# A change to a kernel

A Trainium2 kernel in raw Bass. Each change is traced through the code before it is run; then its result is given, and at the end why.

## The inputs

The reference program's inputs, by name, type and shape:

~~~text
x: float32 [16, 128, 160, 160]
L0_conv_proj_w: float32 [64, 128]
L0_conv_dw1_w3: float32 [64, 1, 3, 3]
L0_conv_dw1_b3: float32 [64]
L0_conv_dw1_w5: float32 [64, 1, 5, 5]
L0_conv_dw1_b5: float32 [64]
L0_conv_dw2_w7: float32 [64, 1, 7, 7]
L0_conv_dw2_b7: float32 [64]
L0_conv_dw2_w9: float32 [64, 1, 9, 9]
L0_conv_dw2_b9: float32 [64]
L0_conv_dw2_w11: float32 [64, 1, 11, 11]
L0_conv_dw2_b11: float32 [64]
L0_conv_att1_w: float32 [2, 64]
L0_conv_att1_b: float32 [2]
L0_conv_att2_w: float32 [3, 64]
L0_conv_att2_b: float32 [3]
L0_conv_sp_w: float32 [2, 2, 7, 7]
L0_conv_sp_b: float32 [2]
~~~

## The kernel

This version passes the check below. Parts that the changes do not touch are left out, as marked.

~~~python
from contextlib import ExitStack
import concourse.bass as bass
from concourse import mybir
ALU = mybir.AluOpType
ACT = mybir.ActivationFunctionType
AX = mybir.AxisListType
F32 = mybir.dt.float32
I32 = mybir.dt.int32
H = W = 160
PIX = H * W
C, C2 = 128, 64
K1 = (3, 5)
K2 = (7, 9, 11)
Q1 = 4
RIN1, ROUT1 = 32, 28
NB1 = 6
T1 = W // Q1
TO1 = T1 + 1
N1 = NB1 * TO1
J1 = 11
WB1 = 8 * RIN1
G = 4
NG = C2 // G
# ... lines 24 to 29 left out
RR, CC = 6, 10
PB = RR * CC
BR, BK = 9, 6
NPHS = (5, 4)
SL = 270
SLO = 243
TY, TJ = 23, 20
WS2 = 360
SHIFTS = ((0, 0), (-1, 0), (1, 0), (0, 1), (-1, 1), (1, 1))
NT = 27
NU2 = 5
ROWS2 = 18
# ... lines 42 to 52 stand in the diff
    with ctx:
        def sb(name, shape, dt=F32):
            return ctx.enter_context(nc.sbuf_tensor(name, shape, dt))
        def sem(name):
            return ctx.enter_context(nc.semaphore(name))
        def dram(name, shape, dt=F32):
            return nc.dram_tensor(name, shape, dt).ap()
        pad1_d = dram("pad1_d", (2 * C2 * J1, 64))
        padsp_d = dram("padsp_d", (28, 128))
# ... lines 62 to 68 stand in the diff
        strip_d = dram("strip_d", (3, BK, 54, 30 * C2))
        map1_d = dram("map1_d", (B, 2, 168, W))
        map2_d = dram("map2_d", (B, 2, 168, W))
        gate_d = dram("gate_d", (B, 168, W))
        X = sb("X", [128, NB1, TO1, C2])
        L = sb("L", [128, SL * C2])
        RX = sb("RX", [128, 15680])
        RA, RE, RO, RS = RX[:, 0:5120], RX[:, 5120:10240], RX[:, 10240:15360], RX[:, 15360:15680]
        xsb = [t.rearrange("p (i w) -> p i w", w=W) for t in (RE, RO)]
        w2t = [RA[:, 720 * j:720 * j + 720].rearrange("p (c z) -> p c z", c=2) for j in range(4)]
        binf = [RA[:, 2880 + 1080 * q:2880 + 1080 * q + 1080] for q in range(2)]
        xc = [RA[:, 512 * q:512 * q + 512] for q in range(XCR)]
# ... lines 81 to 91 stand in the diff
        Lc = L[:, :].rearrange("p (n c) -> p n c", c=C2)
# ... lines 93 to 101 stand in the diff
        wn1 = sb("wn1", [C2, 34])
        projt = sb("projt", [C, C2])
        a1t = sb("a1t", [C2, 2])
# ... lines 105 to 109 left out
        bias1 = sb("bias1", [128, C2])
# ... lines 111 to 119 left out
        tab2 = L[0:C2, 0:3 * TJ * TY * CC].rearrange("p (v j y u) -> p v j y u", v=3, j=TJ, y=TY)
        pad2 = L[0:C2, 13800:13800 + 3 * TY * 29].rearrange("p (v y z) -> p v y z", v=3, y=TY)
        pad1 = L[0:C2, 15801:15801 + 2 * J1 * 64].rearrange("p (v j z) -> p v j z", v=2, j=J1)
        padsp = RA[0:1, 0:28 * 128].rearrange("p (r z) -> p r z", z=128)
        btile = RA[0:C2, 3584:3584 + 3 * WS2].rearrange("p (v z) -> p v z", v=3)
        spw = RA[0:1, 4664:4664 + 196]
        wnat = RS[0:C2, 0:285]
        psA = [ctx.enter_context(nc.psum_tensor(f"psA{i}", [128, 512], F32)) for i in range(2)]
        psB = [ctx.enter_context(nc.psum_tensor(f"psB{i}", [128, 512], F32)) for i in range(2)]
        psC = [ctx.enter_context(nc.psum_tensor(f"psC{i}", [128, 512], F32)) for i in range(4)]
        waits_met = sem("waits_met")
        s_wnat = sem("s_wnat")
# ... lines 132 to 141 stand in the diff
        psum_set = sem("psum_set")
        ident_zero = sem("ident_zero")
# ... lines 144 to 156 left out
        idx_moved = sem("idx_moved")
# ... lines 158 to 164 stand in the diff
        nat1_ready = sem("nat1_ready")
        map1_stored = sem("map1_stored")
        att1_stored = sem("att1_stored")
# ... lines 168 to 182 left out
        sig_done = sem("sig_done")
        gate_sum = sem("gate_sum")
        gate_stored = sem("gate_stored")
        g1_loaded = sem("g1_loaded")
# ... lines 187 to 192 left out
        f2_add = sem("f2_add")
# ... lines 194 to 196 left out
        xa_loaded = [sem(f"xa_loaded{i}") for i in range(3)]
        pr_ready = sem("pr_ready")
        f1_mm = sem("f1_mm")
        f1_add = sem("f1_add")
# ... lines 201 to 206 stand in the diff
                return
            eng.wait_ge(s, value)
        def wait_alone(eng, s, value):
            if isinstance(value, int) and value <= 0:
                return
            eng.wait_ge(s, value)
            eng.sem_inc(waits_met)
        def repeat(eng, lo, hi, body, written=0):
            for i in range(lo, min(lo + written, hi)):
                body(i)
            if lo + written < hi:
                with eng.Fori(lo + written, hi) as i:
                    body(i)
        class Turn:
            def __init__(self, s):
                fixed = isinstance(s, int)
# ... lines 223 to 229 stand in the diff
        def samples(eng, body):
            for s in range(4):
# ... lines 232 to 238 stand in the diff
        def view(ap, offset, dims):
# ... lines 240 to 245 stand in the diff
            return X2[u % 2] * m + (32 * (u // 2 + 1) if u < 4 else 80)
# ... lines 247 to 250 left out
        def _(sp):
            with nc.allow_non_contiguous_dma(reason="small weights, once"):
# ... lines 253 to 264 left out
                for v in range(2):
                    sp.dma_start(b1n[:, v:v + 1], bass.AP(b1[v].tensor, 0, [[1, C2], [1, 1]])).then_inc(s_wnat, 16)
                for v in range(3):
                    sp.dma_start(b2n[:, v:v + 1], bass.AP(b2[v].tensor, 0, [[1, C2], [1, 1]])).then_inc(s_wnat, 16)
                sp.dma_start(attb[:, 0:2], bass.AP(att1_b.tensor, 0, [[2, 1], [1, 2]])).then_inc(s_wnat, 16)
                sp.dma_start(attb[:, 2:5], bass.AP(att2_b.tensor, 0, [[3, 1], [1, 3]])).then_inc(s_wnat, 16)
# ... lines 271 to 290 stand in the diff
                        src = bass.AP(tab2_d.tensor, (v * C2 * TJ + CC * dc) * TY * CC + (5 - rr) * CC,
                                      [[TY * CC, CC], [TJ * TY * CC, C2], [1, 180]])
                        sp.dma_start(w2_d[v, CC * rr:CC * rr + CC, :, 180 * dc:180 * dc + 180], src).then_inc(s_tables, 16)
            def store_map2(m):
                for mm in range(2):
# ... lines 296 to 302 stand in the diff
                                         bass.AP(map1_d.tensor, m * (2 * 168 * W) + k * 168 * W, [[W, 48], [SPB * W, 4], [1, W]])
                                         ).then_inc(min_loaded, 16)
                    for cg in range(2):
                        for k in range(3):
                            n = 10 if (cg, k) == (1, 2) else 30
                            dst = bass.AP(map2_d.tensor, m * (2 * 168 * W) + (mm * 168 + 3) * W + 90 * cg + 30 * k,
                                          [[18 * W, BR], [W, 18], [1, n]])
                            src = Mt[k:NT:3, mm, 540 * cg:540 * cg + 540].rearrange("p (r j) -> p r j", j=30)[:, :, 0:n]
# ... lines 311 to 346 left out
            def store_att1(s):
                wait_alone(sp, conv1_evac, 32 * (s + 1))
                for b in range(NB1):
                    n = min(ROUT1, H - ROUT1 * b)
                    for k in range(Q1):
                        t0, j = (1 if k < 2 else 0), (k + 2) % 4
                        dst = bass.AP(nat_d.tensor, s * (PIX * C2) + (ROUT1 * b * W + j) * C2, [[W * C2, n], [Q1 * C2, T1], [1, C2]])
                        sp.dma_start(dst, X[32 * k:32 * k + n, b, t0:t0 + T1, :]).then_inc(att1_stored, 16)
# ... lines 355 to 361 stand in the diff
                        d0 = p * BK * 54 * 1920 + p0 * 1920
                        f0 = s * (PIX * C2) + (p + 3 * p0) * W * C2
                        for do, fo, strips, run in ((54 * 1920, 15 * C2, 4, 1920), (15 * C2, 0, 1, 960), (5 * 54 * 1920, 135 * C2, 1, 1600)):
                            mid = [[54 * 1920, strips]] if strips > 1 else []
                            mid2 = [[1920, strips]] if strips > 1 else []
                            sp.dma_start(bass.AP(strip_d.tensor, d0 + do, [[1920, n]] + mid + [[1, run]]),
                                         bass.AP(nat_d.tensor, f0 + fo, [[3 * W * C2, n]] + mid2 + [[1, run]])).then_inc(strip_stored, 16)
            def load_g1(m):
                wait_alone(sp, pr_ready, 16 * m)
                sp.dma_start(G1[:, :, :, :].rearrange("p u r j -> p (u r) j"),
                             bass.AP(gate_d.tensor, m * (168 * W), [[10, PX1], [800, 32], [1, 10]])).then_inc(g1_loaded, 16)
            def turn(t):
                s, m = t.s, t.m
                if t.two:
                    store_map2(m)
                    load_maps(m)
                    load_gate(m)
# ... lines 379 to 384 stand in the diff
                        store_xf(m, u)
                        if t.conv2:
# ... lines 387 to 392 left out
                elif t.conv2:
                    sp.wait_ge(s_ones, 1)
                    wait_alone(sp, strip_stored, SST * s)
                    for bc in range(BK):
# ... lines 397 to 435 stand in the diff
                    wait_alone(pool, conv1_mm, 32 * s)
                    wait_alone(pool, out2_stored[0], X2[0] * (s - 2))
                elif b == 1:
                    wait_alone(pool, out2_stored[1], X2[1] * (s - 2))
                    for q in range(3):
                        wait_alone(pool, out1_stored[q], 32 * XA[q] * (s - 3))
# ... lines 442 to 447 left out
            def zero_rows(s, b):
                jb = s * NB1 + b
                if b == 0:
                    wait_alone(pool, conv1_mm, 32 * s)
# ... lines 452 to 455 left out
                rows = slice(0, 2) if b == 0 else slice(H - (ROUT1 * b - 2), RIN1)
                nc.gpsimd.memset(xsb[b % 2][:, rows, :], 0.0).then_inc(x_zeroed, 1)
# ... lines 458 to 473 stand in the diff
            def store_map1(s):
                wait_alone(pool, nat1_ready, s + 1)
                for m in range(2):
                    v = nat1[64 + 32 * m:64 + 32 * m + 28, :].rearrange("p (b w) -> p b w", w=W)
                    d = map1_d[s, m, 3:3 + 140, :].rearrange("(b i) w -> i b w", i=ROUT1)
# ... lines 479 to 526 stand in the diff
                    wait_alone(pool, w2_doubled, 32 * k + 4)
                if t.next:
# ... lines 529 to 539 stand in the diff
            samples(pool, turn)
# ... lines 541 to 557 stand in the diff
                nc.scalar.activation(xc[f % XCR], psA[f % 2][:, :], ACT.Identity).then_inc(xc_ready, 1)
            def evac_proj(s, f, n):
                b, k = divmod(f, NF)
                act.wait_ge(turn_mm, n + 1)
                dst = X[:, b, 0:T1, :].rearrange("p (v t) c -> p t v c", v=2)[:, 4 * k:4 * k + 4, :, :]
                nc.scalar.activation(dst, psB[f % 2][:, :].rearrange("p (t v c) -> p t v c", t=4, v=2),
                                     ACT.Identity).then_inc(proj_evac, 1)
# ... lines 565 to 571 stand in the diff
                for f in range(1, NFS):
# ... lines 573 to 589 stand in the diff
                for hf in range(2):
# ... lines 591 to 594 left out
                    ins.then_inc(sig_done, 1)
# ... lines 596 to 610 left out
            def turn(t):
# ... lines 612 to 614 left out
                if t.two:
                    sigmoids(m)
                if t.new:
# ... lines 618 to 640 stand in the diff
                        last = 2 if t.new else 1
# ... lines 642 to 662 left out
        def _(pe):
# ... lines 664 to 709 left out
            def route(t):
# ... lines 711 to 719 left out
                for n, (o, m, rhs) in enumerate(((32, 2, a1t), (40, 3, a2t), (48, 3, a2t))):
                    ins = nc.tensor.matmul(psA[0][0:1, o:o + m], pooled[:, n:n + 1], rhs[:, :], start=True, stop=True)
# ... lines 722 to 740 stand in the diff
                wait_alone(pe, min_steps, 3 * (m + 1))
                for kw in range(7):
                    ins = nc.tensor.matmul(psB[hf][0:104, 0:320], wsp[0:112, kw, 0:104], minc[0:112, 2 * hf:2 * hf + 2, kw:kw + W],
                                           start=(kw == 0), stop=(kw == 6))
                ins.then_inc(sp_mm, 1)
            def turn_gate(m):
                wait_alone(pe, sig_done, 2 * (m + 1))
# ... lines 748 to 764 left out
            def finish1(n, u):
                pe.wait_ge(pr_ready, 16 * n + u + 1)
                for hb in range(2):
# ... lines 768 to 774 stand in the diff
                wait_alone(pe, bin_ready, 16 * k + g + 1)
                src = binf[q].rearrange("p (c f k b) -> p c f k b", c=G, f=5, k=BK)
                for p in range(2):
                    wait_alone(pe, w2_doubled, 32 * k + 4 * h + 2 * q + p + 1)
                    wait_alone(pe, conv2_evac, k * 32 + 2 * g + p - 1)
                    for ch in range(2):
                        for n, (dr, dc) in enumerate(SHIFTS):
                            a, b = max(0, -dr), min(BR, BR - dr)
                            z = 180 * dc + 60 * (1 - dr)
                            for r in range(2):
                                nf = NPHS[r]
                                for cg in range(2):
                                    kk = 3 - (dc if cg == 1 else 0)
                                    o = psC[2 * p + r][64 * cg:64 * cg + PB, ch * nf * 27:(ch + 1) * nf * 27].rearrange(
                                        "p (f k b) -> p f k b", f=nf, k=3)
                                    rows = slice(64 * r, 64 * r + PB + 1)
                                    ins = nc.tensor.matmul(o[:, :, 0:kk, a:b], w2t[2 * q + p][rows, ch, z:z + PB],
                                                           src[rows, 2 * p + ch, 0:nf, 3 * cg + dc:3 * cg + dc + kk, a + dr:b + dr],
                                                           start=(n == 0), stop=(n == 5), skip_group_check=True)
                    ins.then_inc(conv2_mm, 1)
            def turn(t):
# ... lines 796 to 801 left out
                else:
# ... lines 803 to 816 stand in the diff
                                if halves == 0 and pieces > 0:
                                    wait_alone(pe, g2_ready, m + 1)
                                if pieces == 0:
                                    wait_alone(pe, sig_done, 2 * (m + 1))
# ... lines 821 to 830 left out
                if t.conv2:
                    if isinstance(s, int) and s == 1:
                        pe.wait_ge(psum_set, 1)
                    wait_alone(pe, map2_evac, 6 * (s - 1))
# ... lines 835 to 841 stand in the diff
            for t in psC:
                ins = nc.vector.memset(t[:, :], 1.0)
            ins.then_inc(psum_set, 1)
            dve.wait_ge(s_memset, 1)
# ... lines 846 to 952 left out
            def spread1(s):
                dve.wait_ge(red1_steps, s + 1)
                wait_alone(dve, map1_stored, 64 * s)
                for m in range(2):
                    a = M1[:, m, :].rearrange("p (b t) -> p b t", t=TO1)
                    d = nat1[64 + 32 * m:64 + 32 * m + ROUT1, :].rearrange("p (b t k) -> p b t k", b=NB1, k=Q1)
                    for k in range(Q1):
# ... lines 960 to 973 stand in the diff
            def spread2(m):
# ... lines 975 to 1018 left out
            def finish2(m, u):
# ... lines 1020 to 1022 left out
                for t9 in range(9):
# ... lines 1024 to 1039 left out
                    ins.then_inc(f2_add, 1)
            def gate1(n, u):
                q = u % 2
# ... lines 1043 to 1049 stand in the diff
                dve.wait_ge(xa_loaded[u % 3], xa_count(n, u))
# ... lines 1051 to 1057 stand in the diff
                if t.two:
                    spread2(m)
# ... lines 1060 to 1064 left out
                if t.new:
                    take_x(s, NB1 - 1)
                    stats_total(s)
                    route_means(s)
# ... lines 1069 to 1080 stand in the diff
                                gate1(n, u + 2)
                        if what != "f1" and t.two:
                            if what == "gt":
# ... lines 1084 to 1089 stand in the diff
                                if u < NU2 - 2:
                                    gate2(m, u + 2)
                if t.new:
                    reduce1(s)
# ... lines 1094 to 1104 stand in the diff
            samples(dve, turn)
# ... lines 1106 to 1127 left out
~~~

## The check

Each version is built for the chip and then run in the instruction-level simulator with its race detector on. The run must end, and the outputs must be finite and agree with the reference within bounds. A version can fail by a data race, a semaphore race, a deadlock, NaN or inf, wrong values, a read of memory that it has not written, or a refusal by the build. The simulator fills memory that was never written with NaN and refuses most reads of bytes that still belong to an earlier tile.

## Change 1, to the kernel above

~~~diff
--- before.py
+++ after.py
@@ -42,11 +42,16 @@
 NU1 = 16
 PX1 = 80
 SPB = 40
+W1B = 5
 MEAN_STEPS, ROUTE_STEPS = 17, 30
 AFTER = {0: (("f1", 0),), 1: (("gt", 0), ("f1", 1)), 2: (("f2", 0), ("f1", 2)), 3: (("f2", 1), ("f1", 3)),
          4: (("f2", 2), ("f1", 4)), 5: (("f2", 3), ("f1", 5)), 6: (("f2", 4), ("f1", 6)),
          7: (("f1", 7),), 8: (("f1", 8),), 9: (("f1", 9),), 10: (("f1", 10),),
          11: (("f1", 11),), 12: (("f1", 12), ("f1", 13)), 13: (("f1", 14),), 14: (("f1", 15),), 15: ()}
+AFTER_LAST = {0: (("gt", 0), ("f1", 0), ("f2", 0)), 1: (("f1", 1), ("f1", 2), ("f2", 1)), 2: (("f1", 3), ("f1", 4), ("f2", 2)),
+              3: (("f1", 5), ("f1", 6), ("f2", 3)), 4: (("f1", 7), ("f1", 8), ("f2", 4))}
+AFTER_LAST.update({g: (("f1", g + 4),) for g in range(5, 12)})
+AFTER_LAST.update({g: () for g in range(12, 16)})
 def conv_block(nc, x, proj_w, w1, b1, w2, b2, att1_w, att1_b, att2_w, att2_b, sp_w, sp_b, out):
     B = x.shape[0]
     ctx = ExitStack()
@@ -62,7 +67,6 @@
         band1_d = dram("band1_d", (RIN1, 2, C2, J1 * 32))
         bandsp_d = dram("bandsp_d", (48, 28, 64))
         tab2_d = dram("tab2_d", (3, C2, TJ, TY * CC))
-        w1_d = dram("w1_d", (2, 128, C2, WB1))
         w2_d = dram("w2_d", (3, 64, C2, WS2))
         bias_d = dram("bias_d", (2, C2))
         nat_d = dram("nat_d", (B, H, W, C2))
@@ -81,11 +85,14 @@
         Mt = RA[0:NT, 1536:3696].rearrange("p (m z) -> p m z", m=2)
         nat1 = RA[:, 1536:2496]
         m1 = RA[:, 3696:4336].rearrange("p (b w) -> p b w", b=4)
-        at = [RA[0:PX1, 1280 * q:1280 * q + 1280].rearrange("p (r j c) -> p r j c", r=2, j=10) for q in range(2)]
-        pr = [RA[0:PX1, 2560 + 1280 * q:2560 + 1280 * q + 1280] for q in range(2)]
+        Xf = X[:, :, :, :].rearrange("p b t c -> p (b t c)")
+        at = [[t[0:PX1, 1280 * q:1280 * q + 1280].rearrange("p (r j c) -> p r j c", r=2, j=10) for q in range(2)] for t in (RA, Xf)]
+        pr = [[t[0:PX1, 2560 + 1280 * q:2560 + 1280 * q + 1280] for q in range(2)] for t in (RA, Xf)]
         xf = [RE[:, 0:ROWS2 * W], RO[:, 0:ROWS2 * W]]
-        w1t = [RE[:, 2880 + 1024 * q:2880 + 1024 * q + 1024].rearrange("p (c z) -> p c z", c=G) for q in range(2)]
-        xa = [RX[:, 13120 + 800 * q:13120 + 800 * q + 800] for q in range(3)]
+        MM = sb("MM", [128, 1464])
+        w1t = [t.rearrange("p (c z) -> p c z", c=2) for t in [RE[:, 2880 + 704 * j:2880 + 704 * j + 704] for j in range(3)]
+               + [MM[:, 704 * j:704 * j + 704] for j in range(2)]]
+        xa = [[t[:, 800 * q:800 * q + 800] for q in range(3)] for t in (RX[:, 13120:15520], Xf[:, 5120:7520])]
         sg = RO[64:64 + SPB, 0:1280].rearrange("p (o n) -> p o n", o=2)
         Gt = RO[0:NT, 0:1080]
         Gp = RO[0:NT, 1080:2232].rearrange("p (f z) -> p f z", f=9)
@@ -93,9 +100,9 @@
         ident = sb("ident", [128, 128])
         wsp = sb("wsp", [128, 7, 128])
         minc = sb("minc", [128, 4, W + 6])
-        M1 = sb("M1", [128, 2, N1])
-        M2 = sb("M2", [128, 2, SLO])
-        M2a = sb("M2a", [128, 2, SLO])
+        M1 = MM[:, 0:492].rearrange("p (m z) -> p m z", m=2)
+        M2 = MM[:, 492:978].rearrange("p (m z) -> p m z", m=2)
+        M2a = MM[:, 978:1464].rearrange("p (m z) -> p m z", m=2)
         mask = sb("mask", [32, 18])
         G1 = sb("G1", [PX1, NU1, 2, 10])
         G2s = sb("G2s", [128, SL])
@@ -132,10 +139,12 @@
         s_memset = sem("s_memset")
         s_zeroed = sem("s_zeroed")
         s_pad = sem("s_pad")
-        s_pad_d = sem("s_pad_d")
+        pad1_stored = sem("pad1_stored")
+        pads_stored = sem("pads_stored")
+        tab2_stored = sem("tab2_stored")
+        s_band1 = sem("s_band1")
         s_band = sem("s_band")
         s_tables = sem("s_tables")
-        s_w1 = sem("s_w1")
         s_wsp = sem("s_wsp")
         s_ones = sem("s_ones")
         pad2_done = sem("pad2_done")
@@ -158,7 +167,9 @@
         idx_ready = sem("idx_ready")
         idx_taken = sem("idx_taken")
         bias_loaded = sem("bias_loaded")
-        w1_loaded = [sem(f"w1_loaded{i}") for i in range(2)]
+        w1_loaded = [sem(f"w1_loaded{i}") for i in range(W1B)]
+        w1_steps = sem("w1_steps")
+        w1_ready = sem("w1_ready")
         conv1_mm = sem("conv1_mm")
         conv1_evac = sem("conv1_evac")
         red1_steps = sem("red1_steps")
@@ -201,6 +212,7 @@
         out1_stored = [sem(f"out1_stored{i}") for i in range(3)]
         X2 = (32 + 32 + 16, 32 + 32)
         XA = (6, 5, 5)
+        NZ = 12
         ST1, SST, LND, MP2 = 16 * 24, 16 * 18, 16 * 24, 16 * 12
         def wait(eng, s, value):
             if isinstance(value, int) and value <= 0:
@@ -223,7 +235,11 @@
                 self.s, self.m, self.n, self.k = s, s - 2, s - 3, s - 1
                 self.new = not fixed or s < B
                 self.two = not fixed or 2 <= s <= B + 1
-                self.one = not fixed or 3 <= s <= B + 2
+                self.one = not fixed or 3 <= s <= B + 1
+                if fixed and s == B + 1:
+                    self.n = B - 1
+                self.also = fixed and s == B
+                self.after = AFTER_LAST if fixed and s == B + 1 else AFTER
                 self.conv2 = not fixed or 1 <= s <= B
                 self.next = not fixed or s + 1 < B
                 self.first = 1 if fixed and s <= 1 else 0
@@ -232,7 +248,7 @@
                 body(Turn(s))
             with eng.Fori(4, B - 1) as s:
                 body(Turn(s))
-            for s in range(B - 1, B + 3):
+            for s in range(B - 1, B + 2):
                 body(Turn(s))
         def neg_step(ap, count):
             return bass.AP(ap.tensor, ap.offset, [list(ap.ap[0]), [-1, count]])
@@ -240,6 +256,10 @@
             return bass.AP(ap.tensor, ap.offset + offset, [list(ap.ap[0])] + [list(d) for d in dims])
         def wait_x(eng, s, b):
             eng.wait_ge(x_loaded[b % 2], 16 * (3 * s + b // 2 + 1))
+        def w1_count(s, pair):
+            return 16 * ((7 if pair % W1B < 2 else 6) * s + pair // W1B + 1)
+        def late(n):
+            return 1 if isinstance(n, int) and n >= B - 3 else 0
         def xa_count(n, u):
             return 32 * (XA[u % 3] * n + u // 3 + 1)
         def xf_count(m, u):
@@ -271,20 +291,19 @@
                 sp.dma_start(spbt[:, :], bass.AP(sp_b.tensor, 0, [[0, 128], [1, 2]])).then_inc(s_wnat, 16)
                 for v in range(2):
                     sp.dma_start(bias_d[v:v + 1, :], bass.AP(b1[v].tensor, 0, [[C2, 1], [1, C2]])).then_inc(s_wnat, 16)
-            def expand(band, pad, rows, n, width):
+            def expand(band, pad, rows, n, width, done):
                 sp.dma_start(bass.AP(band.tensor, 0, [[width, n], [n * width, rows], [1, width]]),
-                             bass.AP(pad.tensor, width - 1, [[2 * width, n], [-1, rows], [1, width]])).then_inc(s_band, 16)
-            sp.wait_ge(s_pad_d, 16 * 7)
-            expand(band1_d, pad1_d, RIN1, 2 * C2 * J1, 32)
-            expand(bandsp_d, padsp_d, 48, 28, 64)
-            sp.wait_ge(s_band, 32)
-            for v in range(2):
-                for k in range(Q1):
-                    sp.dma_start(w1_d[v, 32 * k:32 * k + 32, :, :], band1_d[:, v, :, (3 - k) * 32:(3 - k) * 32 + WB1]).then_inc(s_w1, 16)
-            sp.wait_ge(s_memset, 1)
+                             bass.AP(pad.tensor, width - 1, [[2 * width, n], [-1, rows], [1, width]])).then_inc(done, 16)
+            sp.wait_ge(pad1_stored, 16)
+            expand(band1_d, pad1_d, RIN1, 2 * C2 * J1, 32, s_band1)
+            sp.wait_ge(pads_stored, 16 * 5)
+            expand(bandsp_d, padsp_d, 48, 28, 64, s_band)
+            sp.wait_ge(s_band, 16)
+            sp.wait_ge(s_memset, 2)
             for i in range(2):
                 sp.dma_start(wsp[64 * i:64 * i + 48, :, :].rearrange("p k (o z) -> p (k o) z", o=2),
                              bandsp_d[:, 14 * i:14 * i + 14, :]).then_inc(s_wsp, 16)
+            sp.wait_ge(tab2_stored, 16)
             for v in range(3):
                 for rr in range(RR):
                     for dc in range(2):
@@ -296,7 +315,7 @@
                     wait_alone(sp, map2_evac, 6 * m + 3 * mm + 3)
                     if mm == 0:
                         if isinstance(m, int) and m == 0:
-                            sp.wait_ge(s_zeroed, 16 * 6)
+                            sp.wait_ge(s_zeroed, 16 * NZ)
                         wait_alone(sp, map1_stored, 64 * (m + 1))
                         for k in range(2):
                             sp.dma_start(m1[64 * k:64 * k + 48, :, :],
@@ -355,7 +374,7 @@
             def make_strips(s):
                 wait_alone(sp, landed, LND * s)
                 if isinstance(s, int) and s == 0:
-                    sp.wait_ge(s_zeroed, 16 * 6)
+                    sp.wait_ge(s_zeroed, 16 * NZ)
                 wait_alone(sp, att1_stored, ST1 * (s + 1))
                 for p in range(3):
                     for p0, n in row_groups(p):
@@ -379,6 +398,8 @@
                     load_xf(m, 0)
                     wait_alone(sp, g2_mm, m + 1)
                     load_xf(m, 1)
+                    if not t.new and not t.conv2:
+                        load_g1(m)
                     if t.conv2:
                         wait_alone(sp, strip_stored, SST * s)
                     for u in range(NU2):
@@ -397,39 +418,34 @@
                         land(s - 1, bc)
                 if t.new:
                     store_att1(s)
-                if t.two:
+                if t.two and (t.new or t.conv2):
                     load_g1(m)
                 if t.new:
                     make_strips(s)
             samples(sp, turn)
             for q in range(2):
                 sp.wait_ge(out2_stored[q], X2[q] * B)
-            sp.wait_ge(s_w1, 16 * 8)
             sp.wait_ge(s_tables, 16 * 36)
             sp.wait_ge(g1_loaded, 16 * B)
         @block.gpsimd
         def _(pool):
-            nc.gpsimd.memset(X[:, :, :, :].rearrange("p b t c -> p (b t c)"), 0.0)
-            nc.gpsimd.memset(L[:, :], 1.0).then_inc(ident_zero, 1)
-            pool.wait_ge(ident_zero, 1)
             nc.gpsimd.memset(L[0:C2, 13800:17280], 0.0)
-            nc.gpsimd.memset(RA[0:C2, 0:4664], 0.0)
+            nc.gpsimd.memset(RA[0:C2, 0:4664], 0.0).then_inc(s_memset, 1)
+            nc.gpsimd.memset(minc[:, :, :], 0.0)
             nc.gpsimd.memset(RE[:, 0:2 * W], 0.0).then_inc(x_zeroed, 1)
             nc.gpsimd.memset(ident[:, :], 0.0).then_inc(ident_zero, 1)
             nc.gpsimd.memset(wsp[:, :, :], 0.0)
-            nc.gpsimd.memset(minc[:, :, :], 0.0)
             nc.gpsimd.memset(mask[:, :], 1.0)
             nc.gpsimd.memset(G2s[:, :], 1.0).then_inc(s_memset, 1)
-            pool.wait_ge(ident_zero, 2)
+            pool.wait_ge(ident_zero, 1)
             nc.gpsimd.affine_select(ident[:, :], ident[:, :], [[-1, 128]], ALU.not_equal, 1.0, base=0,
                                     channel_multiplier=1).then_inc(ident_ready, 1)
-            pool.wait_ge(s_memset, 1)
+            pool.wait_ge(s_memset, 2)
             nc.gpsimd.affine_select(mask[:, 16:18], mask[:, 16:18], [[0, 2]], ALU.is_ge, 0.0, base=23,
                                     channel_multiplier=-1).then_inc(s_memset, 1)
-            pool.wait_ge(s_memset, 2)
+            pool.wait_ge(s_memset, 3)
             pool.wait_ge(ident_ready, 1)
             pool.wait_ge(x_zeroed, 1)
-            Xf = X[:, :, :, :].rearrange("p b t c -> p (b t c)")
             def load_x(s, b):
                 jb = s * NB1 + b
                 if b == 0:
@@ -458,16 +474,24 @@
                 wait_alone(pool, x_zeroed, 2 * s + (1 if b == 0 else 2))
             load_x(0, 0)
             load_x(0, 1)
-            pool.dma_start(strip_d.rearrange("a b c d -> (a b c d)").rearrange("(p n) -> p n", p=128), Xf[:, 0:14580]).then_inc(s_zeroed, 16)
+            def zero(dst, parts, times, n):
+                pool.dma_start(dst, view(minc[0:parts, :, :], 0, [[0, times], [1, n]])).then_inc(s_zeroed, 16)
+            sd = strip_d.tensor
+            for half in range(2):
+                zero(bass.AP(sd, 480 * half, [[1920, 54], [BK * 54 * 1920, 3], [1, 480]]), 54, 3, 480)
+            zero(bass.AP(sd, 5 * 54 * 1920 + 1600, [[1920, 54], [BK * 54 * 1920, 3], [1, 320]]), 54, 3, 320)
+            for p in range(1, 3):
+                zero(bass.AP(sd, ((p * BK + 1) * 54 + 53) * 1920, [[54 * 1920, 4], [480, 4], [1, 480]]), 4, 4, 480)
+            zero(bass.AP(sd, (BK * 54 + 53) * 1920 + 960, [[BK * 54 * 1920, 2], [480, 2], [1, 480]]), 2, 2, 480)
+            zero(bass.AP(sd, ((BK + 5) * 54 + 53) * 1920, [[BK * 54 * 1920, 2], [400, 4], [1, 400]]), 2, 4, 400)
             for md in (map1_d, map2_d):
-                mv = md.rearrange("b m h w -> (b m) (h w)")
-                pool.dma_start(mv[:, 0:3 * W], Xf[0:2 * B, 0:3 * W]).then_inc(s_zeroed, 16)
-                pool.dma_start(mv[:, 163 * W:168 * W], Xf[0:2 * B, 0:5 * W]).then_inc(s_zeroed, 16)
-            gv = gate_d.rearrange("b h w -> b (h w)")
-            pool.dma_start(gv[:, 160 * W:168 * W], Xf[0:B, 0:8 * W]).then_inc(s_zeroed, 16)
-            pool.wait_ge(s_pad_d, 16 * 7)
-            nc.gpsimd.memset(L[0:C2, 0:17280], 1.0).then_inc(s_ones, 1)
-            pool.wait_ge(s_ones, 1)
+                zero(bass.AP(md.tensor, 0, [[168 * W, 2 * B], [240, 2], [1, 240]]), 2 * B, 2, 240)
+                zero(bass.AP(md.tensor, 163 * W, [[168 * W, 2 * B], [400, 2], [1, 400]]), 2 * B, 2, 400)
+            zero(bass.AP(gate_d.tensor, 160 * W, [[168 * W, B], [640, 2], [1, 640]]), B, 2, 640)
+            def set_ones():
+                pool.wait_ge(tab2_stored, 16)
+                nc.gpsimd.memset(L[:, :], 1.0).then_inc(s_ones, 1)
+                pool.wait_ge(s_ones, 1)
             def double_w2(k, h, j):
                 wait_alone(pool, w2_loaded[j], 16 * (k * 8 + h + 1))
                 nc.gpsimd.tensor_copy(w2t[j][64:128, :, :], w2t[j][0:64, :, :]).then_inc(w2_doubled, 1)
@@ -479,48 +503,56 @@
                     pool.dma_start(d, v[:, 0:5, :]).then_inc(map1_stored, 16)
                     pool.dma_start(map1_d[s, m, 143:163, :], v[0:20, 5, :]).then_inc(map1_stored, 16)
             def load_at(n, u):
-                pool.dma_start(at[u % 2].rearrange("p r j c -> p r (j c)"),
+                pool.dma_start(at[late(n)][u % 2].rearrange("p r j c -> p r (j c)"),
                                bass.AP(nat_d.tensor, n * (PIX * C2) + u * (10 * W * C2), [[10 * C2, PX1], [5 * W * C2, 2], [1, 640]])
                                ).then_inc(at_loaded[u % 2], 16)
             def load_xa(n, u):
                 for k in range(2):
                     src = bass.AP(x.tensor, n * (C * PIX) + u * (10 * W) + 5 * W * k, [[PIX, C2], [1, 800]])
-                    pool.dma_start(xa[u % 3][64 * k:64 * k + 64, :], src).then_inc(xa_loaded[u % 3], 16)
+                    pool.dma_start(xa[late(n)][u % 3][64 * k:64 * k + 64, :], src).then_inc(xa_loaded[u % 3], 16)
             def store_xa(n, u):
                 wait_alone(pool, f1_add, 32 * n + 2 * u + 2)
                 for k in range(2):
                     dst = bass.AP(out.tensor, n * (C * PIX) + u * (10 * W) + 5 * W * k, [[PIX, C2], [1, 800]])
-                    pool.dma_start(dst, xa[u % 3][64 * k:64 * k + 64, :]).then_inc(out1_stored[u % 3], 16)
-            def finish1(t):
-                s, m, n = t.s, t.m, t.n
+                    pool.dma_start(dst, xa[late(n)][u % 3][64 * k:64 * k + 64, :]).then_inc(out1_stored[u % 3], 16)
+            def begin1(t, n):
+                s, m = t.s, t.m
                 wait_alone(pool, f1_mm, 32 * n)
-                wait_alone(pool, map1_stored, 64 * min(s, B) if isinstance(s, int) else 64 * s)
-                if t.new:
+                if late(n):
+                    pool.wait_ge(att1_stored, ST1 * B)
+                    pool.wait_ge(red1_steps, B)
+                else:
+                    wait_alone(pool, map1_stored, 64 * s)
                     wait_alone(pool, turn_mm, NFS * (s + 1))
                     wait_alone(pool, x_summed, NB1 * (s + 1))
-                if t.two:
                     wait_alone(pool, min_steps, 3 * (m + 1))
                 for u in range(2):
                     load_at(n, u)
                 for u in range(2):
                     wait_alone(pool, out1_stored[u], 32 * XA[u] * n)
                     load_xa(n, u)
-                for u in range(NU1):
-                    if u < NU1 - 2:
-                        wait_alone(pool, pr_ready, 16 * n + u + 1)
-                        load_at(n, u + 2)
-                        wait_alone(pool, out1_stored[(u + 2) % 3], xa_count(n, u + 2) - 32)
-                        load_xa(n, u + 2)
-                    store_xa(n, u)
+            def piece1(n, u):
+                if u < NU1 - 2:
+                    wait_alone(pool, pr_ready, 16 * n + u + 1)
+                    load_at(n, u + 2)
+                    wait_alone(pool, out1_stored[(u + 2) % 3], xa_count(n, u + 2) - 32)
+                    load_xa(n, u + 2)
+                store_xa(n, u)
             def turn(t):
-                s, k = t.s, t.k
+                s, n, k = t.s, t.n, t.k
                 if t.new:
                     for b in range(2, NB1):
                         if b == NB1 - 1:
                             zero_rows(s, b)
                         load_x(s, b)
+                if isinstance(s, int) and s == 0:
+                    set_ones()
                 if t.one:
-                    finish1(t)
+                    begin1(t, n)
+                    for u in range(NU1):
+                        piece1(n, u)
+                if t.also:
+                    begin1(t, n + 1)
                 if t.conv2:
                     for j in range(4):
                         double_w2(k, 0, j)
@@ -529,11 +561,18 @@
                     zero_rows(s + 1, 0)
                     load_x(s + 1, 0)
                     load_x(s + 1, 1)
-                if t.conv2:
+                if t.also:
+                    for g in range(NG):
+                        piece1(n + 1, g)
+                        if g < NG - 2:
+                            for p in range(2):
+                                double_w2(k, (g + 2) // 2, 2 * (g % 2) + p)
+                elif t.conv2:
                     def pairs(h):
                         for j in range(4):
                             double_w2(k, h, j)
                     repeat(pool, 1, 8, pairs)
+                if t.conv2:
                     wait_alone(pool, w2_doubled, 32 * (k + 1))
                 if t.new:
                     store_map1(s)
@@ -541,17 +580,18 @@
             for q in range(3):
                 pool.wait_ge(out1_stored[q], 32 * XA[q] * B)
             pool.wait_ge(map1_stored, 64 * B)
-            pool.wait_ge(s_zeroed, 16 * 6)
+            pool.wait_ge(s_zeroed, 16 * NZ)
         @block.scalar
         def _(act):
+            act.wait_ge(s_pad, 1)
+            act.dma_start(pad1_d.rearrange("(v c j) z -> c v (j z)", v=2, c=C2),
+                          pad1.rearrange("p v j z -> p v (j z)")).then_inc(pad1_stored, 16)
+            act.wait_ge(s_pad, 3)
+            act.dma_start(padsp_d.rearrange("(a r) z -> a r z", a=1), padsp).then_inc(pads_stored, 16)
+            for r in range(PB, 64):
+                act.dma_start(w2_d[:, r, :, :].rearrange("v c z -> c v z"), btile).then_inc(pads_stored, 16)
             act.wait_ge(s_pad, 4)
-            act.dma_start(pad1_d.rearrange("(v c j) z -> c v (j z)", v=2, c=C2),
-                          pad1.rearrange("p v j z -> p v (j z)")).then_inc(s_pad_d, 16)
-            act.dma_start(padsp_d.rearrange("(a r) z -> a r z", a=1), padsp).then_inc(s_pad_d, 16)
-            act.dma_start(tab2_d.rearrange("v c j z -> c v (j z)"), tab2.rearrange("p v j y u -> p v (j y u)")).then_inc(s_pad_d, 16)
-            for r in range(PB, 64):
-                act.dma_start(w2_d[:, r, :, :].rearrange("v c z -> c v z"), btile).then_inc(s_pad_d, 16)
-            act.wait_ge(s_pad_d, 16 * 7)
+            act.dma_start(tab2_d.rearrange("v c j z -> c v (j z)"), tab2.rearrange("p v j y u -> p v (j y u)")).then_inc(tab2_stored, 16)
             def drain(s, f, n):
                 act.wait_ge(proj_mm, n + 1)
                 wait(act, turn_mm, n - XCR + 1)
@@ -565,7 +605,7 @@
             def project(s):
                 n0 = NFS * s
                 if isinstance(s, int) and s == 0:
-                    act.wait_ge(s_zeroed, 16 * 6)
+                    act.wait_ge(pads_stored, 16 * 5)
                 drain(s, 0, n0)
                 wait_alone(act, red1_steps, s)
                 wait_alone(act, att1_stored, ST1 * s)
@@ -573,17 +613,23 @@
                     drain(s, f, n0 + f)
                     evac_proj(s, f - 1, n0 + f - 1)
                 evac_proj(s, NFS - 1, n0 + NFS - 1)
-            def load_w1(g, v1):
-                act.dma_start(w1t[g % 2].rearrange("p c z -> p (c z)"),
-                              w1_d[v1, :, G * g:G * g + G, :].rearrange("p c z -> p (c z)")).then_inc(w1_loaded[g % 2], 16)
-            def evac_conv1(s, g):
-                for p in range(2):
-                    wait_alone(act, conv1_mm, s * 32 + 2 * g + p + 1)
-                    for ch in range(2):
-                        c = G * g + 2 * p + ch
-                        ins = nc.scalar.activation(X[:, :, :, c:c + 1].rearrange("p b t c -> p (b t c)"),
-                                                   psA[p][:, ch * N1:(ch + 1) * N1], ACT.Identity, bias=bias1[:, c:c + 1])
-                    ins.then_inc(conv1_evac, 1)
+            def load_w1(pair, v1):
+                act.dma_start(w1t[pair % W1B][0:32, :, :].rearrange("p c z -> p (c z)"),
+                              band1_d[:, v1, 2 * pair:2 * pair + 2, :].rearrange("p c z -> p (c z)")).then_inc(w1_loaded[pair % W1B], 16)
+            def widen_w1(s, pair):
+                t = w1t[pair % W1B]
+                wait_alone(act, w1_loaded[pair % W1B], w1_count(s, pair))
+                nc.scalar.activation(t[32:64, :, 32:352], t[0:32, :, 0:320], ACT.Identity).then_inc(w1_steps, 1)
+            def double_w1(s, pair):
+                t = w1t[pair % W1B]
+                wait_alone(act, w1_steps, 32 * s + pair + 1)
+                nc.scalar.activation(t[64:128, :, 96:352], t[0:64, :, 32:288], ACT.Identity).then_inc(w1_ready, 1)
+            def evac_conv1(s, pair):
+                for ch in range(2):
+                    c = 2 * pair + ch
+                    ins = nc.scalar.activation(X[:, :, :, c:c + 1].rearrange("p b t c -> p (b t c)"),
+                                               psA[pair % 2][:, ch * N1:(ch + 1) * N1], ACT.Identity, bias=bias1[:, c:c + 1])
+                ins.then_inc(conv1_evac, 1)
             def sigmoids(m):
                 wait_alone(act, out2_stored[1], X2[1] * m)
                 wait_alone(act, x_summed, NB1 * min(m + 3, B) if isinstance(m, int) else NB1 * (m + 3))
@@ -618,23 +664,33 @@
                     wait_alone(act, conv1_evac, 32 * s)
                     wait_alone(act, idx_ready, s + 1)
                     if isinstance(s, int) and s == 0:
-                        act.wait_ge(s_w1, 16 * 8)
+                        act.wait_ge(s_band1, 16)
                     v1 = act.value_load(idx[0:1, 0:1], min_val=0, max_val=1)
                     act.sem_inc(idx_taken)
+                    for pair in range(W1B):
+                        load_w1(pair, v1)
                     act.dma_start(bias1[:, :], bass.AP(bias_d.tensor, v1 * C2, [[0, 128], [1, C2]])).then_inc(bias_loaded, 16)
-                    for g in range(2):
-                        load_w1(g, v1)
+                    widen_w1(s, 0)
+                    widen_w1(s, 1)
+                    double_w1(s, 0)
+                    double_w1(s, 1)
                     wait_alone(act, bias_loaded, 16 * (s + 1))
                 for g in range(NG):
                     if t.new:
-                        evac_conv1(s, g)
-                        if g < NG - 2:
-                            load_w1(g + 2, v1)
+                        for pair in (2 * g, 2 * g + 1):
+                            wait_alone(act, conv1_mm, s * 32 + pair + 1)
+                            if pair + W1B < 32:
+                                load_w1(pair + W1B, v1)
+                            if pair + 2 < 32:
+                                widen_w1(s, pair + 2)
+                            evac_conv1(s, pair)
+                            if pair + 2 < 32:
+                                double_w1(s, pair + 2)
                     if g == NG - 2 and t.conv2:
                         wait_alone(act, map1_stored, 64 * s)
                         if t.two:
                             wait_alone(act, min_steps, 3 * (m + 1))
-                        if t.one:
+                        if t.one and not t.also:
                             wait_alone(act, f1_mm, 32 * (n + 1))
                         if isinstance(s, int) and s == 1:
                             act.wait_ge(s_tables, 16 * 36)
@@ -722,19 +778,18 @@
                 ins.then_inc(logits_mm, 1)
                 if t.two:
                     spatial(t.m, 1)
-            def conv1(s, g):
-                pe.wait_ge(w1_loaded[g % 2], 16 * (s * 8 + g // 2 + 1))
-                for p in range(2):
-                    wait(pe, conv1_evac, s * 32 + 2 * g + p - 1)
-                    for ch in range(2):
-                        cc = 2 * p + ch
-                        c = G * g + cc
-                        o = psA[p][:, ch * N1:(ch + 1) * N1].rearrange("p (b t) -> p b t", t=TO1)
-                        rhs = X[:, :, 0:T1, c:c + 1].rearrange("p b t c -> p b (t c)")
-                        nc.tensor.matmul(o[:, :, 0:T1], w1t[g % 2][:, cc, 0:128], rhs, start=True, stop=False, skip_group_check=True)
-                        ins = nc.tensor.matmul(o[:, :, 1:1 + T1], w1t[g % 2][:, cc, 128:256], rhs, start=False, stop=True,
-                                               skip_group_check=True)
-                    ins.then_inc(conv1_mm, 1)
+            def conv1(s, pair):
+                wait_alone(pe, w1_ready, 32 * s + pair + 1)
+                wait_alone(pe, conv1_evac, s * 32 + pair - 1)
+                w = w1t[pair % W1B]
+                for ch in range(2):
+                    c = 2 * pair + ch
+                    o = psA[pair % 2][:, ch * N1:(ch + 1) * N1].rearrange("p (b t) -> p b t", t=TO1)
+                    rhs = X[:, :, 0:T1, c:c + 1].rearrange("p b t c -> p b (t c)")
+                    nc.tensor.matmul(o[:, :, 0:T1], w[:, ch, 96:224], rhs, start=True, stop=False, skip_group_check=True)
+                    ins = nc.tensor.matmul(o[:, :, 1:1 + T1], w[:, ch, 224:352], rhs, start=False, stop=True,
+                                           skip_group_check=True)
+                ins.then_inc(conv1_mm, 1)
             def spatial(m, hf):
                 if isinstance(m, int) and m == 0:
                     pe.wait_ge(s_wsp, 32)
@@ -768,7 +823,7 @@
                     wait(pe, f1_add, 2 * (16 * n + u) + hb - 1)
                     for jj in range(5):
                         j = 5 * hb + jj
-                        ins = nc.tensor.transpose(psB[hb][:, PX1 * jj:PX1 * jj + PX1], pr[u % 2][:, 128 * j:128 * j + 128],
+                        ins = nc.tensor.transpose(psB[hb][:, PX1 * jj:PX1 * jj + PX1], pr[late(n)][u % 2][:, 128 * j:128 * j + 128],
                                                   ident[0:PX1, 0:PX1])
                     ins.then_inc(f1_mm, 1)
             def conv2(k, g, q, h):
@@ -803,14 +858,16 @@
                     wait_alone(pe, f2_add, 45 * m)
                     wait_alone(pe, f1_add, 32 * n)
                     if t.two:
+                        wait_alone(pe, sig_done, 2 * m)
                         turn_map2(m)
                         for hf in range(2):
                             spatial(m, hf)
                 pieces, halves = 0, 0
                 for g in range(NG):
                     if t.new:
-                        conv1(s, g)
-                    for what, u in AFTER[g]:
+                        for pair in (2 * g, 2 * g + 1):
+                            conv1(s, pair)
+                    for what, u in t.after[g]:
                         if what == "f1" and t.one:
                             if t.two:
                                 wait_alone(pe, f2_add, 45 * m + 9 * halves)
@@ -835,7 +892,13 @@
                     def groups(h):
                         for q in range(2):
                             conv2(k, 2 * h + q, q, h)
-                    repeat(pe, 0, 8, groups, t.first)
+                    if t.also:
+                        wait_alone(pe, f2_add, 45 * (m + 1))
+                        for g in range(NG):
+                            conv2(k, g, g % 2, g // 2)
+                            finish1(n + 1, g)
+                    else:
+                        repeat(pe, 0, 8, groups, t.first)
             samples(pe, turn)
         @block.vector
         def _(dve):
@@ -960,14 +1023,16 @@
                         t0 = 1 if k < 2 else 0
                         ins = nc.vector.tensor_copy(d[:, :, :, (k + 2) % 4], a[32 * k:32 * k + ROUT1, :, t0:t0 + T1])
                 ins.then_inc(nat1_ready, 1)
-            def reduce2(k):
-                for part2, lo, hi, dst in ((24, 0, 48, M2a), (32, 48, 64, M2)):
+            def reduce2(k, parts=((24, 0, 48, M2a), (32, 48, 64, M2))):
+                for part2, lo, hi, dst in parts:
                     dve.wait_ge(conv2_evac, 32 * k + part2)
                     src = Lc[0:124, :, lo:hi].rearrange("p (u f k t) c -> p f u k t c", u=NU2, k=3, t=2)
                     for mm, op in ((0, ALU.add), (1, ALU.max)):
                         for par in range(2):
                             nc.vector.tensor_reduce(dst[0:124, mm, :].rearrange("p (f b k) -> p f b k", f=9, k=3)[:, :, par:BR:2, :],
                                                     src[:, :, 0:NU2 - par, :, par, :], AX.X, op).then_inc(red2_parts, 1)
+                if parts[-1][0] < 32:
+                    return
                 dve.wait_ge(red2_parts, 8 * (k + 1))
                 for mm, op in ((0, ALU.add), (1, ALU.max)):
                     nc.vector.tensor_tensor(M2[0:124, mm, :], M2[0:124, mm, :], M2a[0:124, mm, :], op).then_inc(red2_steps, 1)
@@ -1043,7 +1108,7 @@
                 dve.wait_ge(at_loaded[q], 16 * (8 * n + u // 2 + 1))
                 wait(dve, f1_mm, 2 * (16 * n + u) - 2)
                 g = G1[:, u:u + 1, :, :].rearrange("p u r j -> p (u j) r").unsqueeze(3).broadcast_to([PX1, 10, 2, C2])
-                nc.vector.tensor_tensor(pr[q].rearrange("p (j r c) -> p j r c", j=10, r=2), at[q].rearrange("p r j c -> p j r c"), g,
+                nc.vector.tensor_tensor(pr[late(n)][q].rearrange("p (j r c) -> p j r c", j=10, r=2), at[late(n)][q].rearrange("p r j c -> p j r c"), g,
                                         ALU.mult).then_inc(pr_ready, 1)
             def finish1(n, u):
                 q = u % 2
@@ -1051,7 +1116,7 @@
                 for hb in range(2):
                     dve.wait_ge(f1_mm, 2 * (16 * n + u) + hb + 1)
                     src = psB[hb][:, 0:5 * PX1].rearrange("p (j r g) -> p r g j", j=5, r=5)
-                    d = xa[u % 3].rearrange("p (r g j) -> p r g j", r=5, j=10)[:, :, :, 5 * hb:5 * hb + 5]
+                    d = xa[late(n)][u % 3].rearrange("p (r g j) -> p r g j", r=5, j=10)[:, :, :, 5 * hb:5 * hb + 5]
                     nc.vector.tensor_tensor(d, src, d, ALU.add).then_inc(f1_add, 1)
             def turn(t):
                 s, m, n, k = t.s, t.m, t.n, t.k
@@ -1069,12 +1134,12 @@
                     route_indices(s)
                 if t.two:
                     sum_gate(m)
-                if t.one:
+                if t.one and (t.new or t.conv2):
                     wait_alone(dve, g1_loaded, 16 * (n + 1))
                     for u in range(2):
                         gate1(n, u)
                 for g in range(NG):
-                    for what, u in AFTER[g]:
+                    for what, u in t.after[g]:
                         if what == "f1" and t.one:
                             finish1(n, u)
                             if u < NU1 - 2:
@@ -1084,6 +1149,10 @@
                                 spread_gate(m)
                                 take_gate(m)
                                 gate2(m, 0)
+                                if not t.new and not t.conv2:
+                                    wait_alone(dve, g1_loaded, 16 * (n + 1))
+                                    for v in range(2):
+                                        gate1(n, v)
                                 gate2(m, 1)
                             else:
                                 finish2(m, u)
@@ -1094,11 +1163,22 @@
                 if t.next:
                     take_x(s + 1, 0)
                     take_x(s + 1, 1)
-                if t.conv2:
+                if t.also:
+                    wait_alone(dve, g1_loaded, 16 * (n + 2))
+                    for u in range(2):
+                        gate1(n + 1, u)
+                    for u in range(NU1):
+                        finish1(n + 1, u)
+                        if u < NU1 - 2:
+                            gate1(n + 1, u + 2)
+                        if u == 13:
+                            reduce2(k, ((24, 0, 48, M2a),))
+                    reduce2(k, ((32, 48, 64, M2),))
+                elif t.conv2:
                     reduce2(k)
                 if t.new:
                     if isinstance(s, int) and s == 0:
-                        dve.wait_ge(s_pad_d, 16 * 7)
+                        dve.wait_ge(s_zeroed, 16 * NZ)
                     spread1(s)
             for b in range(2):
                 take_x(0, b)
~~~

### Trace

1. Inventory of the diff.
- Constants `W1B`, `AFTER_LAST`, `NZ = 12`; `w1_d` dropped.
- `at`, `pr`, `xa` gain a second home in `Xf`. `w1t` becomes five buffers (three in RE, two in the new `MM`). M1, M2 and M2a move into `MM`.
- `s_pad_d` splits into `pad1_stored`, `pads_stored` and `tab2_stored`. `s_band1`, `w1_steps` and `w1_ready` are new.
- Turn: last s is B+1, `also` at s = B, new schedule.
- SP: table setup waits, `load_g1` placement. Pool: fewer memsets, zero DMAs from `minc`, `set_ones`, and `begin1`/`piece1`.
- ACT: setup stores, widening of w1. PE: conv1 per pair, interleaved conv2/finish1. DVE: split reduce2, late gate1.

2. Zero DMAs. Calls: 2 halves, 1 for strip 5, 2 in the `p` loop, 1, 1, then 4 for the maps and 1 for the gate: 12 = NZ. `strip_d` has 3*6*54*1920 elements. Columns 0:960 of block 0 and 1600:1920 of block 5 are zeroed. Row 53 is zeroed for p = 1, 2, where image rows 160 and 161 do not exist. `make_strips` writes runs of 1920, 960 and 1600, so the union is complete. The source `minc` has 4*166 = 664 floats and the longest read is 640. A repeated source is allowed by the Trainium skill's DMA page. `minc` is memset before `s_memset` 2, which Pool waits for. DVE waits `s_zeroed` at s = 0 before later use of `minc`. This closes.

3. X is no longer memset. Projection writes t 0:40 for all blocks, conv1 reads `0:T1`, and evacuation writes all 41 columns. The PSUM column 40 comes from the second matmul, overwritten because its bit is clear. No unwritten X byte is read.

4. w1 contents. Rows 0:32 hold band columns 0:352. `widen_w1` gives row 32+p column z the value band[z-32]. `double_w1` copies 0:64, 32:288 into 64:128, 96:352. At column 96+z' groups k = 0..3 hold band[96+z'], [64+z'], [32+z'], [z'], which equals the old `(3-k)*32+z'`. Columns 0:32 of rows 32:64 stay unwritten, but nobody reads them.

5. w1 counts. Buffers 0 and 1 take 7 loads (pairs 0..30 and 1..31), the others 6, matching `w1_count`. Load pair+5 follows `conv1_mm` pair+1, so PE has released the buffer. Pair 0 loads 5 and widens 2; pair 26 loads 31; pair 29 widens 31. `w1_ready` totals 32. The evacuation wait `pair-1` releases `psA[pair%2]`.

6. Does MM collide with the maps? `idx_ready` comes from DVE after the previous `spread1`. `sigmoids(m)` precedes the w1 loads on ACT and depends on the map2 chain, so M2 has been read. Reduce1 is in left-out lines; it follows the conv loop on DVE. No printed line breaks this.

7. Late home in Xf. `late(n)` is 1 for B-3, B-2 and B-1. `begin1` then waits `att1_stored` ST1*B and `red1_steps` B, so X is idle. at occupies 0:2560, pr 2560:5120, xa 5120:7520, all disjoint. Because RA is then free of at/pr, ACT may skip its `f1_mm` wait at s = B; the B-4 pieces were waited for one turn earlier.

8. Could turn B deadlock? Pool piece g waits `f1_add`, which needs PE `conv2(k, g)` then `finish1`. `conv2` g needs doubled weights, issued in iteration g-2 (h = (g+2)//2, j = 2*(g%2)+p). For g = 0, 1 they come from h = 0 beforehand; g = 13 issues the last. DVE part one at u = 13 needs evacuation count 24, produced by groups up to 11. `g1_loaded` 16*(B-1) comes from SP `load_g1(B-2)` after `pr_ready` 16*(B-2), met by the B-3 pieces. No cycle.

9. Last turn. n = m = B-1. SP loads G1 after `g2_mm`; DVE waits 16*B after `gate2(m, 0)`, then does gate1(0), gate1(1). PE order gt, f1 0, f2 0 matches DVE. The 16 f1 pieces sum as 1+2+2+2+2+7 = 16. This closes, with hidden PE lines not guessed at.

10. Setup waits. `pads_stored` is one padsp plus rows 60..63: 5 increments, awaited as 80 by ACT before RA is reused as xc. DVE's nat1 write into RA follows through `conv1_evac`. DVE's map and table lines are left out; `s_pad` order 1, 3, 4 cannot be checked.

11. L reuse. The removed block waited `s_pad_d, 16 * 7`, which covered pad1, padsp, tab2 and btile. The new `set_ones` has only `pool.wait_ge(tab2_stored, 16)`, then `nc.gpsimd.memset(L[:, :], 1.0)`. The memset covers L columns 15801:17209 of partitions 0:64, which is `pad1`, the source of the DMA that increments `pad1_stored`. Is that read ordered before the memset?

12. `pad1_stored` is awaited only by SP. In turn 0 Pool has done only `load_x` and `zero_rows` before `set_ones`; their waits there on other engines come from PE and DVE, and ACT's project waits `pads_stored`, not pad1. SP's signals after the pad1 wait (`s_band1`, `s_band`, `s_wsp`) lead to no signal that Pool waits for before `set_ones`. ACT issues pad1 then tab2 on one queue with no wait on the first. The Trainium skill's DMA page says completion is not FIFO per issuing engine and that the completion semaphore is the ordering to use. It also says a strongly ordered increment follows earlier writes of the same SDMA engine, and both transfers have 64 outer rows, so k = 16 on both. On the chip the read is therefore likely finished, but no semaphore edge says so.

13. Weighing. The arithmetic, counts and schedule all close. The one open place is the Pool memset of L against the pad1 DMA read, a loss of a wait that the passing code had. If the detector orders transfers only through their own semaphores, it will report this in turn 0. If it grants same-queue order, the version is expected to pass. The forecast leans narrowly to a data race.

Verdict before the run: it fails with a data race (chance of passing: 48 in 100).

### Result

The version passed the check. It also gave the right result on a Trainium2 chip.

## Why change 1 passed

A near version failed with a data race:

~~~text
RaceCondition: Single-core race (core 0)
WRITE(strip_d) without proper synchronization with prior op WRITE(strip_d) that updates s_zeroed to 16, but this WRITE only waited on s_zeroed >= 0. Both are SDMA packets (numbered per (queue, engine) ring, over the whole run, in the order their producers registered them): prior is packets on SWDGE queue 0 (qPoolDynamic) engines 0,1,2,3,4,5,6,7,8 (#2 on engine 0); current is packets on SWDGE queue 0 (qPoolDynamic) engines 0,11,12,13,14,15 (#5 on engine 0): the two DMAs spray these bytes over their engines differently (or the simulator does not know which engine moves which byte of one of them, [cut]
[cut]
~~~

From that version to this one:

~~~diff
--- before.py
+++ after.py
@@ -213,5 +213,5 @@
         X2 = (32 + 32 + 16, 32 + 32)
         XA = (6, 5, 5)
-        NZ = 10
+        NZ = 12
         ST1, SST, LND, MP2 = 16 * 24, 16 * 18, 16 * 24, 16 * 12
         def wait(eng, s, value):
@@ -482,5 +482,7 @@
             zero(bass.AP(sd, 5 * 54 * 1920 + 1600, [[1920, 54], [BK * 54 * 1920, 3], [1, 320]]), 54, 3, 320)
             for p in range(1, 3):
-                zero(bass.AP(sd, (p * BK * 54 + 53) * 1920, [[54 * 1920, BK], [480, 4], [1, 480]]), BK, 4, 480)
+                zero(bass.AP(sd, ((p * BK + 1) * 54 + 53) * 1920, [[54 * 1920, 4], [480, 4], [1, 480]]), 4, 4, 480)
+            zero(bass.AP(sd, (BK * 54 + 53) * 1920 + 960, [[BK * 54 * 1920, 2], [480, 2], [1, 480]]), 2, 2, 480)
+            zero(bass.AP(sd, ((BK + 5) * 54 + 53) * 1920, [[BK * 54 * 1920, 2], [400, 4], [1, 400]]), 2, 4, 400)
             for md in (map1_d, map2_d):
                 zero(bass.AP(md.tensor, 0, [[168 * W, 2 * B], [240, 2], [1, 240]]), 2 * B, 2, 240)
~~~

The tightest place is the set of zero DMAs into `strip_d`. They are issued back to back on Pool with no wait between them, so they must not share a byte.

The two `half` calls write columns 0:960 of block 0 for all 54 rows and three p. The next call writes columns 1600:1920 of block 5. Row 53 for p = 1 and 2 is then completed by three disjoint shapes: blocks 1 to 4 in full, block 0 from `+ 960`, and block 5 up to column 1600 (4 times 400). That makes 7 calls, plus 4 for the maps and 1 for the gate, equal to `NZ = 12`.

The near version wrote row 53 of all `BK` = 6 blocks, again covering 0:960 of block 0 and 1600:1920 of block 5. Its message fits: the prior write on engines 0 to 8 is a 54-row call (k = 9) and brings `s_zeroed` to 16, the current one on six engines is a `BK`-row call (k = 6). The pair is likely the first `half` call and p = 1. The deciding rule is in the DMA page and the message: sharing one queue does not order two writes to the same bytes, here spread over different engines.

The `L` memset is also safe. Its hazard is a DMA read, covered by `tab2_stored`.

The trace in hindsight. Step 12 went wrong. It treated `pool.wait_ge(tab2_stored, 16)` as giving no order to the `pad1` transfer, and cited only that completion is not FIFO, that the completion semaphore is the ordering to use and that earlier writes are covered by the strongly ordered increment. The access at risk is a read of `pad1`. The DMA page says that, within one queue of one engine, a later descriptor's completion guarantees that an earlier one has finished reading. Both transfers are issued by ACT, `pad1` first, and the step itself found k = 16 for both. On HWDGE these are the same 16 engines, and the full 16 of `tab2_stored` covers every ring. Those facts close the suspicion; step 13 left it conditional and forecast a data race.

Step 2 checked that the union of the zero DMAs is complete and counted 12, but never asked whether two of them overlap. That was the risk the near version met. Its other numbers hold.

To carry over. When one fill is split into several unwaited DMAs, check that the destination ranges are disjoint as well as complete. When a later DMA's semaphore replaces an earlier one's, ask whether the old transfer's read or its write is at risk, and whether both use the same queue and the same engines.
